# A change to a kernel

A Trainium2 kernel in Tile. Each change is traced through the code before it is run; then its result is given, and at the end why.

## The inputs

The reference program's inputs, by name, type and shape:

~~~text
x: float32 [32, 128, 512]
ctx_2048: float32 [32, 128, 512]
L0_attn_Wq: float32 [512, 512]
L0_attn_Wk: float32 [512, 512]
L0_attn_Wv: float32 [512, 512]
L0_attn_Wo: float32 [512, 512]
L0_xattn_gamma: float32 []
L0_ffn_w1: float32 [2048, 512]
L0_ffn_b1: float32 [2048]
L0_ffn_ln_g: float32 [2048]
L0_ffn_ln_b: float32 [2048]
L0_ffn_w2: float32 [512, 2048]
L0_ffn_b2: float32 [512]
~~~

## The kernel

This version passes the check below. Parts that the changes do not touch are left out, as marked.

~~~python
from contextlib import ExitStack
import heapq
import numpy as np
import concourse.bass as bass
import concourse.tile as tile
from concourse import mybir
from concourse.masks import make_identity
from concourse._compat import with_exitstack
F32 = mybir.dt.float32
F32R = mybir.dt.float32r
BF16 = mybir.dt.bfloat16
FP8 = mybir.dt.float8e4
# ... lines 13 to 16 left out
AX = mybir.AxisListType
PSUM = bass.MemoryType.PSUM
DRAM = bass.MemoryType.DRAM
P = 128
NB = 32
S = 128
D = 512
NH = 16
HD = D // NH
XH = 8
XD = S // XH
DI = 2048
NC = D // P
NI = DI // P
# ... lines 31 to 40 stand in the diff
    c = np.zeros((P, NCONST), np.float32)
    inv = (1.0 / np.float32(10000.0) ** (np.arange(0, HD, 2, dtype=np.float32) / np.float32(HD))).astype(np.float32)
    ang = np.outer(np.arange(S, dtype=np.float32), inv).astype(np.float32).astype(np.float64)
    c[:, COSQ:COSQ + 16] = np.cos(ang) / np.sqrt(HD)
    c[:, SINQ:SINQ + 16] = np.sin(ang) / np.sqrt(HD)
    c[:, COSK:COSK + 16] = np.cos(ang)
    c[:, SINK:SINK + 16] = np.sin(ang)
    return c
# ... lines 49 to 55 stand in the diff
        self.left, self.free_at = 0, 0.0
        self.readers, self.writers = [], []
class Op:
    __slots__ = ("kind", "engine", "cost", "fn", "deps", "bufs", "new", "at", "rel", "prio", "end", "lat")
class Plan:
    LAG = 0.2
    SAME = {"DVE": 0.13, "Pool": 0.1}
    slack = 0.1
# ... lines 64 to 68 left out
    def buf(self, tag, name=None):
        n, hist, count, pool, shape, dtype, ring = self.tags[tag]
        self.tags[tag][2] += 1
        name = name or f"{tag}_{count}"
        def make(k):
            if ring:
                return ring[k % n]
            return pool.tile(list(shape), dtype, tag=tag, name=name, bufs=n)
        return Buf(tag, make)
    def op(self, kind, cost, fn, ins=(), outs=(), prio=0.0, lat=None, rel=0.0, join=False):
        o = Op()
        o.kind, o.engine, o.cost, o.fn, o.end = kind, kind.split(".")[0], cost, fn, None
        o.at, o.prio = prio, prio + self.off.get(kind, self.off.get("Pool" + kind[kind.index("."):], 0.0))
        o.rel = rel
        o.lat = self.LAG if lat is None else lat
        o.deps, o.new = [], []
        o.bufs = list(dict.fromkeys(list(ins) + list(outs)))
        for b in ins:
            o.deps += b.writers
        for b in outs:
            if not b.writers:
                o.new.append(b)
            if not join:
                o.deps += b.writers + b.readers
        o.deps = list(dict.fromkeys(o.deps))
        for b in ins:
            b.readers.append(o)
        for b in outs:
            b.writers.append(o)
        for b in o.bufs:
            b.left += 1
        self.kinds.setdefault(kind, []).append(o)
# ... lines 101 to 103 left out
                if o.at >= at - 1e-6:
                    o.at -= by
                    o.prio -= by
    def start(self, o):
        t = max(self.free.get(o.engine, 0.0), o.rel)
        for d in o.deps:
            if d.end is None:
                return None
            t = max(t, d.end + (self.SAME.get(o.engine, 0.0) if d.engine == o.engine and d.lat <= self.LAG else d.lat))
        for b in o.new:
            n, hist = self.tags[b.tag][:2]
            if len(hist) >= n:
                if hist[-n].left:
                    return None
                t = max(t, hist[-n].free_at + self.LAG)
        return t
    def run(self, then=()):
        then = dict(then)
        self.free = {}
        first = len(self.nc.cur_bb.bb.instructions)
        heads = {k: 0 for k in self.kinds}
        while heads:
            best = None
            for k, i in heads.items():
                o = self.kinds[k][i]
                t = self.start(o)
                if t is not None:
                    key = (int(t / self.slack), o.prio)
# ... lines 132 to 134 left out
            _, t, o = best
            for b in o.new:
                hist = self.tags[b.tag][1]
                b.t = b.make(len(hist))
                hist.append(b)
            o.fn()
            o.end = t + o.cost
            self.free[o.engine] = o.end
            for b in o.bufs:
                b.left -= 1
                b.free_at = max(b.free_at, o.end + (o.lat if o.lat > self.LAG else 0.0))
            heads[o.kind] += 1
            if heads[o.kind] == len(self.kinds[o.kind]):
                del heads[o.kind]
                if o.kind in then:
                    then[o.kind]()
        prev = {}
        for i in list(self.nc.cur_bb.bb.instructions)[first:]:
# ... lines 153 to 159 left out
def decoder_kernel(ctx: ExitStack, tc: tile.TileContext, x, xT, cx, cxT, wqkT, wvT, woT, gamma,
                   w1T, b1, ln_g, ln_b, w2T, b2, cst, out):
    nc = tc.nc
    def pool(stack, name, bufs=1, **kw):
        return stack.enter_context(tc.tile_pool(name=name, bufs=bufs, **kw))
    const = pool(ctx, "const")
# ... lines 166 to 173 stand in the diff
    nc.gpsimd.memset(none, -1.0)
    gam = const.tile([P, 1], F32, tag="gam", name="gam")
    w1q = const.tile([P, NC, DI], FP8, tag="w1q", name="w1q")
    w2q = const.tile([P, NI, D], FP8, tag="w2q", name="w2q")
# ... lines 178 to 186 stand in the diff
        small = pool(st1, "sma")
        ps = pool(st1, "psa", 2, space=PSUM)
        st2 = ExitStack()
        wqkv = pool(st2, "wqkv", side="right")
        pl = Plan(nc, tc, OFF1)
        NB1 = C1['nb']
        cs = wts.tile([P, NCONST], F32, tag="cs", name="cs")
# ... lines 194 to 203 stand in the diff
                                pattern=[[-1, S]], channel_multiplier=1)
        vring = [wts.tile([P, NC * XH, 2 * XD], F32, tag=f"v1{i}", name=f"v1{i}") for i in range(2)]
        for t in vring:
# ... lines 207 to 213 stand in the diff
                ("oh", 2, (P, NC, S), F32R), ("ol", 2, (P, NC, S), F32R), ("ya", 2, (P, D), F32),
                ("x1", 2, (P, D), F32)):
            pl.tag(name, n, pa, shape, dtype)
        pl.tag("v1", 2, ring=vring)
        pl.tag("w", 4, ring=(None,) * 4)
        for name, shape in (("nm", (P, 4)), ("den", (P, 4)), ("rd", (P, 4)), ("st", (P, 6)), ("mv", (P, 2)),
                            ("rsa", (P, 1)), ("rs", (P, 1)), ("nm1", (P, 1)), ("wtot", (P, 1)), ("wsc", (P, 1))):
            pl.tag(name, 4, small, shape)
        for name, n in (("mm", C1['mm']), ("tr", C1['tr']), ("sc", C1['sc']), ("po", C1['po'])):
            pl.tag(name, n, ps, (P, D))
        pl.tag("part", 2, wts, (P, 16))
        def dma(kind, fn, kb, ins=(), outs=(), prio=0.0, rel=0.0):
            pl.op("SP." + kind, max(0.55, kb / 340), fn, ins, outs, prio, 2.2 + kb / 340, rel)
        def split_weight(name, wts, src, cols):
            hi = wts.tile([P, NC, cols], F32R, tag=f"{name}h", name=f"{name}h")
            lo = wts.tile([P, NC, cols], F32R, tag=f"{name}l", name=f"{name}l")
            halves = []
            for j in range(cols // 512):
                sl = slice(j * 512, (j + 1) * 512)
                w = pl.buf("w")
                halves.append(w)
                def part(c, sl=sl, w=w):
                    t = pl.buf("wst")
                    dma("w", lambda: nc.sync.dma_start(t.t, src[:, c, sl]), 262, (), (t,), -1.0)
# ... lines 238 to 241 left out
                    pl.op("DVE.wl", 0.6, lambda: nc.vector.tensor_tensor(
                        lo[:, c, sl], t.t, hi[:, c, sl].bitcast(F32), ALU.subtract), (t,), (w,), -1.0)
                for c in range(NC):
                    part(c)
            return hi, lo, halves
        def en(e):
            return nc.vector if e == "DVE" else nc.gpsimd
        def cp(e):
            return nc.scalar.copy if e == "ACT" else nc.vector.tensor_copy
        XS, ROT, PV, QK, PT, OH, X1 = {}, {}, {}, {}, {}, {}, {}
        def load(b):
            at = b
            XS[b] = xt, xs = pl.buf("xt"), pl.buf("xs")
            dma("x", lambda: nc.sync.dma_start(xt.t, xT[b]), 262, (), (xt,), at, (b - 1.5) * 17.8)
            dma("x", lambda: nc.sync.dma_start(xs.t, x[b]), 262, (), (xs,), at, (b - 0.5) * 17.8)
        def project(kind, pq, parts, w, sl, wb, prio):
            steps = [(a, t, c) for a, t in ((0, 0), (1, 0), (0, 1)) for c in range(NC)]
            m = C1['pc']
            for i in range(0, 12, m):
                def mm(i=i):
                    for k in range(i, i + m):
                        a, t, c = steps[k]
# ... lines 264 to 287 stand in the diff
            pl.op(e + ".ct", 0.4 if e == "DVE" else 1.9, lambda: en(e).tensor_scalar(
                v1.t[:, :, 0:XD], t2.t, 1.0, None, ALU.mult), (t2,), (v1,), at)
            dma("cv", lambda: nc.sync.dma_start(c_d[b], v1.t), 512, (v1,), (), at)
        def stage_q(b):
            at = b
            xt, xs = XS[b]
            xh, xl = pl.buf("xh"), pl.buf("xl")
            e = C1['xhe']
            pl.op(e + ".xh", 0.52 if e == "ACT" else 0.34, lambda: cp(e)(xh.t, xt.t), (xt,), (xh,), at)
            pl.op("Pool.xl", 1.225, lambda: nc.gpsimd.tensor_tensor(xl.t, xt.t, xh.t.bitcast(F32), ALU.subtract),
                  (xt, xh), (xl,), at)
            ROT[b] = []
            for side, (co, so) in enumerate(((COSQ, SINQ), (COSK, SINK))):
                rope(b, side, co, so, xh, xl, at + 0.2 * side)
            pv, v = pl.buf("mm"), pl.buf("v")
            project("qkv", pv, (xh, xl), wv, slice(0, D), wv[2][0], at + 0.4)
            pl.op("ACT.v", 0.48, lambda: nc.scalar.copy(v.t, pv.t), (pv,), (v,), at + 0.4)
            PV[b] = v
        def rope(b, side, co, so, xh, xl, at):
            pq, ra, rb = pl.buf("mm"), pl.buf("ra"), pl.buf("rb")
            project("qkv", pq, (xh, xl), wqk, slice(side * D, (side + 1) * D), wqk[2][side], at)
            cos = cs[:, co:co + 16].unsqueeze(1).to_broadcast([P, 2 * NH, 16])
            sin = cs[:, so:so + 16].unsqueeze(1).to_broadcast([P, NH, 16])
            def products():
                v4 = pq.t.rearrange("p (h t f) -> p h t f", t=2, f=16)
                nc.vector.tensor_tensor(ra.t.rearrange("p h t f -> p (h t) f"),
                                        pq.t.rearrange("p (g f) -> p g f", f=16), cos, ALU.mult)
                nc.vector.tensor_tensor(rb.t[:, :, 0, :], v4[:, :, 1, :], sin, ALU.mult)
                nc.vector.tensor_tensor(rb.t[:, :, 1, :], v4[:, :, 0, :], sin, ALU.mult)
            pl.op("DVE.rope", 1.3, products, (pq,), (ra, rb), at)
            def sums():
                nc.gpsimd.tensor_tensor(ra.t[:, :, 0, :], ra.t[:, :, 0, :], rb.t[:, :, 0, :], ALU.subtract)
                nc.gpsimd.tensor_tensor(ra.t[:, :, 1, :], ra.t[:, :, 1, :], rb.t[:, :, 1, :], ALU.add)
            pl.op("Pool.rope", 1.38, sums, (ra, rb), (ra,), at)
            ROT[b].append(ra)
        def stage_s(b):
            at = b
            qk = []
            for side in range(2):
                def turn(side=side):
                    pt, t, ra = pl.buf("tr"), pl.buf("qkT"), ROT[b][side]
                    def tr():
                        r = ra.t.rearrange("p h t f -> p (h t f)")
                        for c in range(NC):
                            nc.tensor.transpose(pt.t[:, c * P:(c + 1) * P], r[:, c * P:(c + 1) * P], ident)
                    pl.op("PE.qkT", 0.44, tr, (ra,), (pt,), at)
                    e = C1['qke']
                    pl.op(e + ".qkT", 0.48 if e == "ACT" else 0.6, lambda: cp(e)(
                        t.t.rearrange("p a b -> p (a b)"), pt.t), (pt,), (t,), at)
                    qk.append(t)
                turn()
            qT, kT = qk
            PT[b] = []
            def head(h):
                p = at + 0.2 + 0.15 * h
                r = slice(32 * h, 32 * h + 32)
                sc, nm, pr, den, rd = pl.buf("sc"), pl.buf("nm"), pl.buf("pr"), pl.buf("den"), pl.buf("rd")
                def scores():
                    for c in range(NC):
                        nc.tensor.matmul(sc.t[:, c * P:(c + 1) * P], qT.t[r, c, :], kT.t[r, c, :],
                                         start=True, stop=True)
                pl.op("PE.sc", 0.875, scores, (qT, kT), (sc,), p)
                pl.op("DVE.mask", 0.6, lambda: nc.vector.tensor_tensor(
                    pr.t, sc.t.rearrange("p (a b) -> p a b", b=S), cmask.unsqueeze(1).to_broadcast([P, 4, S]), ALU.add),
                    (sc,), (pr,), p)
                pl.op("DVE.nm", 0.6, lambda: nc.vector.tensor_reduce(nm.t, pr.t, AX.X, ALU.max, negate=True),
                      (pr,), (nm,), p)
                def exps():
                    for c in range(NC):
                        nc.scalar.activation(pr.t[:, c, :], pr.t[:, c, :], AF.Exp, bias=nm.t[:, c:c + 1],
                                             accum_out=den.t[:, c:c + 1])
                pl.op("ACT.exp", 1.55, exps, (pr, nm), (pr, den), p)
                pl.op("DVE.rd", 0.1, lambda: nc.vector.reciprocal(rd.t, den.t), (den,), (rd,), p)
                e = C1['pre'][h]
                pl.op(e + ".pr", 0.6 if e == "DVE" else 1.01, lambda: en(e).tensor_tensor(
                    pr.t, pr.t, rd.t.unsqueeze(2).to_broadcast([P, 4, S]), ALU.mult), (pr, rd), (pr,), p)
                p2 = p
                pt, t = pl.buf("tr"), pl.buf("prT")
                def turn():
                    for c in range(NC):
                        nc.tensor.transpose(pt.t[:, c * P:(c + 1) * P], pr.t[:, c, :], ident)
                pl.op("PE.prT", 0.44, turn, (pr,), (pt,), p2)
                e2 = C1['prTe'][h]
                pl.op(e2 + ".prT", 0.48 if e2 == "ACT" else 0.6, lambda: cp(e2)(
                    t.t.rearrange("p a b -> p (a b)"), pt.t), (pt,), (t,), p2)
# ... lines 373 to 375 left out
        def stage_o(b):
            at = b
            po, oh, ol, v = pl.buf("po"), pl.buf("oh"), pl.buf("ol"), PV[b]
            xs = XS[b][1]
            pt = PT[b]
            def weigh():
                for c in range(NC):
                    for h in range(4):
                        n = 4 * c + h
                        nc.tensor.matmul(po.t[32 * h:32 * h + 32, c * P:(c + 1) * P], v.t[:, n * HD:(n + 1) * HD],
                                         pt[h].t[:, c, :], start=True, stop=True)
            pl.op("PE.pv", 1.2, weigh, pt + [v], (po,), at)
            pl.op("ACT.oh", 0.48, lambda: nc.scalar.copy(oh.t.rearrange("p a b -> p (a b)"), po.t), (po,), (oh,), at)
            pl.op("DVE.ol", 0.6, lambda: nc.vector.tensor_tensor(
                ol.t.rearrange("p a b -> p (a b)"), po.t, oh.t.bitcast(F32).rearrange("p a b -> p (a b)"),
                ALU.subtract), (po, oh), (ol,), at)
            py, y, x1 = pl.buf("mm"), pl.buf("ya"), pl.buf("x1")
            project("wo", py, (oh, ol), wo, slice(0, D), wo[2][0], at)
            pl.op("DVE.y", 0.6, lambda: nc.vector.tensor_tensor(y.t, py.t, xs.t, ALU.add), (py, xs), (y,), at)
            st, mv, ra, rs, nm = pl.buf("st"), pl.buf("mv"), pl.buf("rsa"), pl.buf("rs"), pl.buf("nm1")
# ... lines 396 to 399 left out
            def scale():
                nc.gpsimd.tensor_scalar(nm.t, mv.t[:, 0:1], -1.0, None, ALU.mult)
                nc.gpsimd.tensor_scalar(ra.t, mv.t[:, 1:2], 1.0, EPS, ALU.mult, ALU.add)
                nc.gpsimd.tensor_tensor(rs.t, ra.t, nhalf, ALU.pow)
            pl.op("Pool.y", 0.9, scale, (mv,), (nm, ra, rs), at)
            e = C1['lne']
# ... lines 406 to 412 stand in the diff
            def size(j):
                at = (0.5 * k + 0.2 * j / n) * C1['wl']
                t = pl.buf("wst")
                dma("wq", lambda: nc.sync.dma_start(t.t, src[:, j * 512:(j + 1) * 512]), 262, (), (t,), at, (C1["wq"] + at) * 17.8)
                pl.op("ACT.wq", 0.62, lambda: nc.scalar.activation(t.t, t.t, AF.Abs, accum_out=part.t[:, j:j + 1]),
                      (t,), (t, part), at)
            for j in range(n):
                size(j)
            at = (0.5 * k + 0.2) * C1['wl']
            pl.op("DVE.wq", 0.1, lambda: nc.vector.tensor_reduce(tot.t, part.t, AX.X, ALU.add), (part,), (tot,), at)
            pl.op("PE.wq", 0.22, lambda: nc.tensor.matmul(pt.t[:, 0:1], ones, tot.t, start=True, stop=True),
                  (tot,), (pt,), at)
            def scale():
                nc.vector.tensor_scalar(wmean[:, k:k + 1], pt.t[:, 0:1], 1.0 / (D * DI), 1e-5, ALU.mult, ALU.max)
                nc.vector.reciprocal(sc.t, wmean[:, k:k + 1])
                nc.vector.tensor_scalar(wback[:, k:k + 1], wmean[:, k:k + 1], 1e-5, None, ALU.mult)
            pl.op("DVE.wq", 0.33, scale, (pt,), (sc,), at)
            def quant(j):
                at = (0.5 * k + 0.2 + 0.3 * j / n) * C1['wl']
                t = pl.buf("wst")
                dma("wq", lambda: nc.sync.dma_start(t.t, src[:, j * 512:(j + 1) * 512]), 262, (), (t,), at, (C1["wq"] + at) * 17.8)
                pl.op("Pool.wq", 0.76, lambda: nc.gpsimd.tensor_scalar(t.t, t.t, sc.t, MAGIC, ALU.mult, ALU.add),
                      (t, sc), (t,), at)
                def step():
                    nc.vector.tensor_scalar(t.t, t.t, MAGIC, 1.0, ALU.subtract, ALU.min)
                    nc.vector.tensor_scalar(dst[:, j * 512:(j + 1) * 512], t.t, -1.0, None, ALU.max, saturate=False)
                pl.op("DVE.wq", 0.7, step, (t,), (t,), at)
# ... lines 440 to 442 left out
        wqk = split_weight("wqk", wqkv, wqkT, 2 * D)
        wv = split_weight("wv", wqkv, wvT, D)
        wo = split_weight("wo", wts, woT, D)
# ... lines 446 to 452 left out
            stage_s(b)
            stage_o(b)
        pl.slack = C1['slack']
        NQ = CFG['NQ']
        kring, qring = [], []
        def early():
# ... lines 459 to 472 stand in the diff
    pb = pool(ctx, "pb", 2)
    cb = pool(ctx, "cb")
    ps = pool(ctx, "psb", 2, space=PSUM)
    b1_b = cb.tile([P, DI], F32, tag="b1_b", name="b1_b")
    g_b = cb.tile([P, DI], F32, tag="g_b", name="g_b")
    bb_b = cb.tile([P, DI], F32, tag="bb_b", name="bb_b")
    b2_b = cb.tile([P, D], F32, tag="b2_b", name="b2_b")
    magic = cb.tile([P, 1], F32, tag="magic", name="magic")
    nc.gpsimd.memset(magic, MAGIC)
    pl = Plan(nc, tc, OFF2)
    NB2 = CFG['nb']
    NQ = CFG['NQ']
    for name, n, shape, dtype in (
            ("cT", CFG["cT"], (P, NC * XH, 2 * XD), F32),
            ("ex", CFG['ex'], (P, 2, D), F32), ("f", CFG["f"], (P, D), F32), ("num", CFG["num"], (P, D), F32), ("x1", CFG["x1"], (P, D), F32),
            ("rden", CFG["rden"], (P, D), F32), ("x2", CFG["x2"], (P, D), F32), ("x2b", CFG["xb"], (P, D), F32), ("q1", CFG["q1"], (P, D), FP16),
            ("q1T", 2, (P, NC, P), FP16), ("z", CFG["z"], (P, DI), F32), ("q2", 2, (P, DI), FP16),
            ("q2T", CFG["q2T"], (P, NI, P), FP16), ("t1", 1, (P, D), F32)):
        pl.tag(name, n, pb, shape, dtype)
    pl.tag("kp", NQ, ring=kring)
# ... lines 493 to 499 stand in the diff
        pl.tag(name, 4 if shape[1] > 8 else 8, sm2, shape, dtype)
    for name, n, shape in (("mx", CFG["mx"], (P, CFG["mxw"], D)), ("sT", CFG["sT"], (P, CFG["stw"], D)), ("acc", CFG['acc'], (P, D)), ("m", CFG['m'], (P, D))):
        if n:
            pl.tag(name, n, ps, shape)
    pl.tag("F", 3, dram, (XH, 2 * XD, D))
    pl.tag("rd", 3, dram, (XH, D))
    def dma(kind, fn, kb, ins=(), outs=(), prio=0.0, rel=0.0):
        pl.op("SP." + kind, max(0.55, kb / 340), fn, ins, outs, prio, 2.2 + kb / 340, rel)
    consts = []
    for i, (t, src, kb) in enumerate([
            (b1_b, b1, 1048), (b2_b, b2, 262), (g_b, ln_g, 1048), (bb_b, ln_b, 1048)]):
        pl.tag(f"const{i}", 1, ring=(t,))
# ... lines 512 to 590 stand in the diff
        return CFG['last_' + key] if last(b) else CFG[key]
    def bank(b, use):
        t = eng(b, 'bank_' + use)
        v = pl.buf(t)
        return v
    def flat(v):
        t = v.t
        return t if len(t.shape) == 2 else t.rearrange("p a b -> p (a b)")
    def width(b, use):
        t = eng(b, "bank_" + use)
        return CFG[{"mx": "mxw", "sT": "stw"}[t]] if t != "m" else 1
    def cp(e):
        return nc.scalar.copy if e == "ACT" else nc.vector.tensor_copy
    F, SS = {}, {}
    def b2_(b, g):
        at = b + 0.5 * g
        k, q, v, acc, f = K[b, g], Q[b, g], V[b], pl.buf("acc"), pl.buf("f")
# ... lines 608 to 635 stand in the diff
        at += 0.5
        e = CFG['acce']
        pl.op(e + ".acc", 0.5 if e == "ACT" else 0.6, lambda: cp(e)(f.t, acc.t), (acc,), (f,), at)
        if g == 0:
            F[b] = pl.buf("F")
        fd = F[b]
        dma("f", lambda: nc.sync.dma_start(fd.t[4 * g:4 * g + 4].rearrange("h t c -> (h t) c"), f.t), 262,
            (f,), (fd,), at)
    def scaled(e, p, o, v, sl, sc, sh, prio, ins, outs, mv=None):
        w = sl.stop - sl.start
        if e == "ACT":
            nb = pl.buf("nb")
            if mv is None:
                pl.op("Pool." + p, 0.26, lambda: nc.gpsimd.tensor_tensor(nb.t, sh.t, sc.t, ALU.mult), (sh, sc), (nb,), prio)
            else:
                pl.op("Pool." + p, 0.3, lambda: nc.gpsimd.tensor_scalar(nb.t, mv.t[:, 0:1], sc.t, -1.0, ALU.mult, ALU.mult),
                      (mv, sc), (nb,), prio)
            pl.op("ACT." + p, 0.28 + 0.000833 * w, lambda: nc.scalar.activation(
                o.t[:, sl], v.t[:, sl], AF.Identity, scale=sc.t, bias=nb.t), list(ins) + [nb], outs, prio)
        else:
            cost = 0.05 + 0.0006 * w if e == "DVE" else 0.33 + 0.000833 * w
            pl.op(e + "." + p, cost + 0.1, lambda: en(e).tensor_scalar(
                o.t[:, sl], v.t[:, sl], sh.t, sc.t, ALU.add, ALU.mult), ins, outs, prio)
    def layernorm(b, y, o, p, prio, ss=None):
        st, mv, ra, rs, nm = pl.buf("st"), pl.buf("mv"), pl.buf("rsa"), pl.buf("rs"), pl.buf("nm")
# ... lines 661 to 664 left out
        e = eng(b, 'lne')
        def scale():
            nc.gpsimd.tensor_scalar(ra.t, mv.t[:, 1:2], 1.0, EPS, ALU.mult, ALU.add)
            nc.gpsimd.tensor_tensor(rs.t, ra.t, nhalf, ALU.pow)
            if e == "Pool":
                nc.gpsimd.tensor_scalar(nm.t, mv.t[:, 0:1], -1.0, None, ALU.mult)
        pl.op("Pool." + p, 0.9 if e == "Pool" else 0.72, scale, (mv,), (nm, ra, rs) if e == "Pool" else (ra, rs), prio)
        if e == "DVE":
            pl.op("DVE." + p + "n", 0.456, lambda: nc.vector.tensor_scalar(
                o.t, y.t, mv.t[:, 0:1], rs.t, ALU.subtract, ALU.mult), (y, mv, rs), (o,), prio)
        else:
            scaled(e, p + "n", o, y, slice(0, D), rs, nm, prio, (y, nm, rs) if e == "Pool" else (y, mv, rs), (o,),
                   mv)
        if ss is not None:
            pl.op("Pool." + p, 0.33, lambda: nc.gpsimd.tensor_scalar(ss.t, mv.t[:, 1:2], rs.t, rs.t, ALU.mult, ALU.mult),
                  (mv, rs), (ss,), prio)
    def en(e):
        return nc.vector if e == "DVE" else nc.gpsimd
    def rsqrt(src, mul, add, v, ra, rs, p, prio):
        def fn():
            nc.gpsimd.tensor_scalar(ra.t, src(), mul, add, ALU.mult, ALU.add)
            nc.gpsimd.tensor_tensor(rs.t, ra.t, nhalf, ALU.pow)
        pl.op("Pool." + p, 0.73, fn, (v,), (ra, rs), prio)
    def final(b):
        at = b
        f = F.pop(b)
        den, num, x1, rd, rden = pl.buf("den"), pl.buf("num"), pl.buf("x1"), pl.buf("rd"), pl.buf("rden")
        dma("fd", lambda: nc.sync.dma_start(den.t, f.t[:, XD, :].rearrange("h (a c) -> h a c", c=32)), 16, (f,), (den,), at)
        dma("fn", lambda: nc.sync.dma_start(num.t, f.t[:, 0:XD, :]), 262, (f,), (num,), at)
        dma("fx", lambda: nc.sync.dma_start(x1.t, x1_d[b]), 262, (), (x1,), at, 30.0 * b + 15.0)
        def recip():
            nc.vector.reciprocal(den.t, den.t)
            nc.vector.tensor_scalar(den.t, den.t, gam, None, ALU.mult)
        pl.op("DVE.rd", 0.5, recip, (den,), (den,), at)
        dma("fr", lambda: nc.sync.dma_start(rd.t.rearrange("h (a c) -> (h a) c", c=32), den.t), 16, (den,), (rd,), at)
        dma("fb", lambda: nc.sync.dma_start(rden.t, rd.t.unsqueeze(1).to_broadcast([XH, XD, D])), 262, (rd,), (rden,), at)
        X2[b] = x2 = pl.buf("x2")
        e0 = eng(b, "y0e")
        pl.op(e0 + ".y", 0.62 if e0 == "DVE" else 1.225, lambda: en(e0).tensor_tensor(num.t, num.t, rden.t, ALU.mult), (num, rden), (num,), at)
        e = eng(b, 'ye')
        pl.op(e + ".y", 0.62 if e == "DVE" else 1.225, lambda: en(e).tensor_tensor(num.t, num.t, x1.t, ALU.add),
              (num, x1), (num,), at)
        SS[b] = pl.buf("ssv") if CFG["ssv"] else None
        layernorm(b, num, x2, "y", at, SS[b])
    def scales(b, ss, am, n, k, c, dq, p, prio):
        ra, rs, top = pl.buf("rsa"), pl.buf("rs"), pl.buf("top")
        on_dve = eng(b, 'sce') == "DVE"
        def root():
            nc.gpsimd.tensor_scalar(ra.t, ss.t, 1e-10 / n, 1e-10 * EPS, ALU.mult, ALU.add)
            nc.gpsimd.tensor_tensor(rs.t, ra.t, nhalf, ALU.pow)
            nc.gpsimd.tensor_tensor(ra.t, ra.t, rs.t, ALU.mult)
        pl.op("Pool." + p, 0.9, root, (ss,), (ra, rs), prio)
        def fn():
            e = nc.vector if on_dve else nc.gpsimd
            e.tensor_scalar(top.t, am.t, ra.t, 1.0 / 127.0, ALU.max, ALU.mult)
            if on_dve:
                nc.vector.reciprocal(c.t, top.t)
            else:
                nc.gpsimd.tensor_tensor(c.t, top.t, none, ALU.pow)
            e.tensor_scalar(dq.t, top.t, wback[:, k:k + 1], rs.t, ALU.mult, ALU.mult)
        pl.op(f"{'DVE' if on_dve else 'Pool'}.{p}m", 0.46 if on_dve else 1.1, fn, (am, ra, rs), (top, c, dq), prio)
    Z = {}
    def steps(mode, p, o, v, c, t, prio, ins, w):
        if mode[0] == "m":
            e = {"a": "ACT", "d": "DVE", "p": "Pool"}[mode[1]]
            def fn():
                if e == "ACT":
                    nc.scalar.activation(t.t, v.t, AF.Identity, scale=c.t, bias=magic)
                else:
                    en(e).tensor_scalar(t.t, v.t, c.t, MAGIC, ALU.mult, ALU.add)
# ... lines 735 to 741 left out
        while lo < len(mode):
# ... lines 743 to 746 left out
            def fn(e=e, sl=sl):
                i = o.t.bitcast(I16)[:, sl]
                if e == "ACT":
                    nc.scalar.activation(i, v.t[:, sl], AF.Copy, scale=c.t)
                else:
                    nc.vector.tensor_scalar(i, v.t[:, sl], c.t, None, ALU.mult)
# ... lines 753 to 755 left out
    def up_(b):
        at = b
# ... lines 758 to 771 left out
        pl.op(e4 + ".x2b", 0.62 if e4 == "DVE" else 1.225, lambda: en(e4).tensor_tensor(x2b.t, x2.t, b2_b, ALU.add), (x2, consts[-3]), (x2b,), at)
        pl.op("SP.q1T", 0.75, lambda: nc.sync.dma_start_transpose(q1T.t, q1.t), (q1,), (q1T,), at, 2.7)
        z, zs, nmu = pl.buf("z"), pl.buf("zs"), pl.buf("nmu")
        W = width(b, "z")
        def up(n):
            pz = bank(b, "z")
            sl = slice(n * 512, (n + W) * 512)
            def mm():
# ... lines 780 to 790 left out
        at = bs[-1]
# ... lines 792 to 797 left out
        bufs = [v for z in zz for v in z[:2]]
        pl.op("ACT.gelu", (2.56 if last(bs[-1]) else 3.84) + 3.7 * len(bs), gelu, bufs, bufs, at)
    def down_(b):
        at = b
        z, zs, nmu, x2b = Z.pop(b)
        zm = eng(b, 'zm')
        parts = len(zm)
# ... lines 805 to 807 left out
        q2, ra, rs, zv = pl.buf("q2"), pl.buf("rsa"), pl.buf("rs"), pl.buf("ss")
# ... lines 809 to 822 left out
                pl.op(e + kind, 0.148 + 0.0021 * w if e == "Pool" else 0.05 + 0.00105 * w, lambda: en(e).tensor_tensor(
                    t(), t(), other[:, sl], op), src, (zc,), at)
# ... lines 825 to 845 left out
        at = b
# ... lines 847 to 854 left out
        py = bank(b, "py")
        def down(n):
            def mm():
# ... lines 858 to 880 left out
    pl.slack = CFG['slack']
    pl.boost(NB2 - CFG["tb2"], CFG["boost"])
    end = pl.run()
def kernel(x, ctx_2048, L0_attn_Wq, L0_attn_Wk, L0_attn_Wv, L0_attn_Wo, L0_xattn_gamma,
# ... lines 885 to 887 left out
    def rows(w):
# ... lines 889 to 894 left out
    wq, wk = np.asarray(L0_attn_Wq)[split], np.asarray(L0_attn_Wk)[split]
# ... lines 896 to 924 left out
~~~

## The check

Each version is built for the chip and then run in the instruction-level simulator with its race detector on. The run must end, and the outputs must be finite and agree with the reference within bounds. A version can fail by a data race, a semaphore race, a deadlock, NaN or inf, wrong values, a read of memory that it has not written, or a refusal by the build. The simulator fills memory that was never written with NaN and refuses most reads of bytes that still belong to an earlier tile. Tile gives a tile its slot at its first write; tiles of one tag take their slots in the order in which the code first writes them, while other ready work may be reordered; a deadlock over slots is found when the kernel is built.

## Change 1, to the kernel above

~~~diff
--- before.py
+++ after.py
@@ -31,10 +31,9 @@
 EPS = 1e-5
 MAGIC = 12582912.0
 NEG = -1e30
-Q_PARTS = (0, 1, 2, 0, 1, 0)
-K_PARTS = (0, 0, 0, 1, 1, 2)
-NPR = 6 * XD
-NROW = NPR + 3
+NPR = 3 * XD
+NROW = NPR + 1
+HALF = 64
 COSQ, SINQ, COSK, SINK = 0, 16, 32, 48
 NCONST = 64
 def constants():
@@ -49,7 +48,7 @@
 CFG = dict(y0e='Pool', x2be='Pool', q2T=1, q1=2, tb2=5, boost=1.0, bank_mT='mx', bank_q1T='m', bank_z='m', bank_q2T='mx', bank_py='m', early=5, gm=1, ssv=1, NQ=4, cT=3, f=2, num=1, x1=2, rden=2, x2=2, nb=32, mx=3, sT=3, acc=1, m=1, ex=8, mTe='DVE', acce='ACT', q1e='ACT', q2e='ACT', mse='Pool', lne='Pool', ye='Pool', sce='Pool', mxw=1, stw=1, pair=1, z=3, xb=3, slack=0.126, last_mse='DVE', last_lne='DVE', last_ye='Pool', last_sce='DVE', last_y0e='Pool', last_bank_mT='sT', last_bank_q1T='m', last_bank_z='m', last_bank_q2T='mx', last_bank_py='sT', zm='APPP', last_zm='F', q1m='mp', q2m='ad', last_q1m='mp', last_q2m='d')
 OFF2 = {'Pool.zt': 32.97, 'Pool.zb': 10.12, 'SP.q1T': -33.89, 'SP.q2T': -25.03, 'SP.const': 8.3, 'x.kq': 7.58, 'SP.v': 6.3, 'PE.mx': 32.55, 'DVE.mx': 46.29, 'Pool.ms': -11.15, 'PE.mT': -51.04, 'DVE.mT': -18.04, 'SP.m': -65.66, 'PE.sT': -34.55, 'ACT.ex': -64.48, 'PE.pv': 35.35, 'ACT.acc': -108.33, 'SP.f': 28.74, 'SP.fd': 34.31, 'SP.fn': -21.32, 'SP.fx': -30.95, 'DVE.rd': -5.27, 'SP.fr': -64.53, 'SP.fb': -9.3, 'Pool.y': -5.46, 'DVE.y': -83.63, 'DVE.c1': 49.52, 'Pool.c1': -87.98, 'Pool.x2b': 9.33, 'PE.c1': 38.82, 'DVE.z': -130.28, 'ACT.gelu': 43.8, 'DVE.nmu': -9.46, 'ACT.sq': 102.74, 'Pool.zn': 16.77, 'ACT.sq2': 71.51, 'DVE.am2': 94.88, 'Pool.c2': -54.15, 'DVE.q2': -34.78, 'PE.c2': 62.57, 'DVE.c3': 95.97, 'Pool.c3': -68.79, 'SP.out': -62.35, 'SP.kq': 54.02, 'DVE.zn': 19.87, 'DVE.q2a': -3.2, 'DVE.ms': 82.72, 'DVE.zb': 34.45, 'ACT.q2a': 7.79, 'Pool.q1a': -75.82, 'DVE.q1': 41.56, 'Pool.yn': 0.05, 'Pool.c1m': 7.06, 'ACT.zt': -9.94, 'Pool.c2m': -14.95, 'Pool.c3n': 10.85, 'DVE.yn': 22.22, 'DVE.c1m': 4.44, 'DVE.c2m': -7.16, 'DVE.c3n': 10.04}
 OFF1 = {'SP.x': 3.12, 'SP.cx': 4.72, 'SP.ct': 8.52, 'SP.cv': -13.69, 'SP.cs': -11.87, 'ACT.cs': 2.7, 'DVE.cs': 25.9, 'DVE.ct': 10.41, 'PE.qkT': -39.01, 'DVE.qkT': -7.36, 'PE.sc': -16.57, 'DVE.mask': 34.8, 'DVE.nm': -47.02, 'ACT.exp': 5.85, 'DVE.rd': -15.34, 'Pool.pr': -13.29, 'DVE.pr': 28.52, 'PE.prT': 2.36, 'ACT.prT': -3.06, 'DVE.prT': 14.25, 'Pool.x1': -14.6, 'Pool.xs': 0.3, 'PE.pv': -2.1, 'ACT.oh': -9.63, 'DVE.ol': -7.39, 'PE.wo': 4.68, 'DVE.y': -11.41, 'Pool.y': -9.68, 'SP.x1': -7.64, 'ACT.xs': 13.17, 'DVE.xs': 21.5, 'SP.xs': -7.93, 'SP.wq': 17.35, 'DVE.wq': 12.04, 'PE.wq': 1.17, 'ACT.wq': 1.99, 'Pool.wq': 24.28, 'SP.w': -53.54, 'ACT.w': 11.91, 'DVE.wl': 21.09, 'DVE.w': -38.83, 'Pool.xl': 20.71, 'PE.qkv': 0.45, 'DVE.rope': -1.68, 'Pool.rope': -29.92, 'ACT.v': -15.97, 'ACT.xh': -44.41, 'Pool.cs': -9.71}
-C1 = dict(xs=4, pr=5, prT=7, ra=3, qkT=4, sp=3, spr=2, xhe='ACT', lne='Pool', s1e='Pool', s2e='ACT', cxl=-0.5, wq=3.0, nb=32, wst=4, mm=3, tr=3, sc=1, po=1, pc=4, spe='DVE', cte='DVE', qke='DVE', pre=['DVE', 'Pool', 'Pool', 'Pool'], prTe=['DVE', 'ACT', 'ACT', 'ACT'], wl=24.0, slack=0.02)
+C1 = dict(xs=4, pr=5, prT=7, ra=3, qkT=4, sp=3, xhe='ACT', lne='Pool', cxl=-0.5, wq=3.0, nb=32, wst=4, mm=3, tr=3, sc=1, po=1, pc=4, cs_hi='ACT', cs_lo='Pool', xs_hi='ACT', xs_lo='DVE', cte='DVE', qke='DVE', pre=['DVE', 'Pool', 'Pool', 'Pool'], prTe=['DVE', 'ACT', 'ACT', 'ACT'], wl=24.0, slack=0.02)
 class Buf:
     def __init__(self, tag, make):
         self.tag, self.make, self.t = tag, make, None
@@ -166,8 +165,6 @@
     dram = pool(ctx, "dram", 1, space=DRAM)
     ident = const.tile([P, P], F32, tag="ident", name="ident")
     make_identity(nc, ident)
-    identb = const.tile([P, P], BF16, tag="identb", name="identb")
-    nc.vector.tensor_copy(identb, ident)
     nhalf = const.tile([P, 1], F32, tag="nhalf", name="nhalf")
     nc.gpsimd.memset(nhalf, -0.5)
     none = const.tile([P, 1], F32, tag="none", name="none")
@@ -178,9 +175,19 @@
     wmean = const.tile([P, 2], F32, tag="wmean", name="wmean")
     wback = const.tile([P, 2], F32, tag="wback", name="wback")
     x1_d = [dram.tile([P, D], F32, tag=f"x1d{b}", name=f"x1d{b}") for b in range(NB)]
-    q_d = [dram.tile([6, XD, XH, D], BF16, tag=f"qd{b}", name=f"qd{b}") for b in range(NB)]
+    q_d = [dram.tile([2, XD, XH, D], F32, tag=f"qd{b}", name=f"qd{b}") for b in range(NB)]
     c_d = [dram.tile([P, NC * XH, 2 * XD], F32, tag=f"cd{b}", name=f"cd{b}") for b in range(NB)]
-    k_d = [dram.tile([6, XD, XH, D], BF16, tag=f"kd{b}", name=f"kd{b}") for b in range(NB)]
+    k_d = [dram.tile([2, XD, XH, D], F32, tag=f"kd{b}", name=f"kd{b}") for b in range(NB)]
+    def fetch(t, d, g, keys):
+        rows = t.bitcast(F32).rearrange("(p r) j c -> p r j c", p=2)
+        src = d[:, :, 4 * g:4 * g + 4, :].rearrange("s t (p j) c -> p (s t) j c", p=2)
+        for p in range(2):
+            if keys:
+                nc.sync.dma_start(rows[p, 0:XD], src[p, 0:XD])
+                nc.sync.dma_start(rows[p, XD:NPR], src[p])
+            else:
+                nc.sync.dma_start(rows[p, 0:2 * XD], src[p])
+                nc.sync.dma_start(rows[p, 2 * XD:NPR], src[p, 0:XD])
     with ExitStack() as st1:
         wts = pool(st1, "wts")
         pa = pool(st1, "pa", 2)
@@ -194,10 +201,8 @@
         nc.sync.dma_start(cs, cst)
         ones = wts.tile([P, P], F32, tag="ones", name="ones")
         nc.gpsimd.memset(ones, 1.0)
-        oneb = wts.tile([P, 3 * 4 * D // P], BF16, tag="oneb", name="oneb")
-        nc.gpsimd.memset(oneb, 1.0)
-        ones_d = dram.tile([3, 4, D], BF16, tag="ones", name="ones_d")
-        nc.sync.dma_start(ones_d.rearrange("s h c -> (s h c)").rearrange("(p n) -> p n", p=P), oneb)
+        ones_d = dram.tile([1, 2, D], F32, tag="ones", name="ones_d")
+        nc.sync.dma_start(ones_d.rearrange("s h c -> (s h c)").rearrange("(p n) -> p n", p=P), ones[:, 0:2 * D // P])
         cmask = wts.tile([P, S], F32, tag="cmask", name="cmask")
         nc.gpsimd.memset(cmask, 0.0)
         nc.gpsimd.affine_select(out=cmask, in_=cmask, compare_op=ALU.is_ge, fill=NEG, base=0,
@@ -207,7 +212,7 @@
             nc.gpsimd.memset(t[:, :, XD:], 1.0)
         for name, n, shape, dtype in (
                 ("xt", 2, (P, NC, S), F32), ("xs", C1["xs"], (P, D), F32), ("wst", C1['wst'], (P, 512), F32),
-                ("sp", C1["sp"], (P, 3, D), BF16), ("spr", C1["spr"], (P, D), F32), ("cx", 2, (P, D), F32),
+                ("sp", C1["sp"], (P, 2, D), F32R), ("cx", 2, (P, D), F32),
                 ("ct", 2, (P, NC * XH, XD), F32), ("xh", 2, (P, NC, S), F32R), ("xl", 2, (P, NC, S), F32R),
                 ("ra", C1["ra"], (P, NH, 2, 16), F32), ("rb", 2, (P, NH, 2, 16), F32), ("v", 2, (P, D), F32),
                 ("qkT", C1["qkT"], (P, NC, S), F32), ("pr", C1["pr"], (P, 4, S), F32), ("prT", C1["prT"], (P, 4, S), F32),
@@ -264,24 +269,20 @@
                         nc.tensor.matmul(pq.t, parts[a].t[:, c, :], w[t][:, c, sl], start=k == 0, stop=k == 11)
                 used = [parts[0]] + ([parts[1]] if i + m > 4 else [])
                 pl.op("PE." + kind, 0.216 * m, mm, used + [wb], (pq,), prio)
-        def split3(kind, v, dst, parts, prio):
-            sp, r = pl.buf("sp"), pl.buf("spr")
-            e = C1['spe']
+        def split2(kind, v, dst, prio):
+            sp = pl.buf("sp")
+            e, e1 = C1[kind + '_hi'], C1[kind + '_lo']
             pl.op(f"{e}.{kind}", 0.48 if e == "ACT" else 0.34, lambda: cp(e)(sp.t[:, 0, :], v.t), (v,), (sp,), prio)
-            e1, e2 = C1['s1e'], C1['s2e']
-            pl.op(f"{e1}.{kind}", 0.6 if e1 == "DVE" else 1.225, lambda: en(e1).tensor_tensor(
-                r.t, v.t, sp.t[:, 0, :], ALU.subtract), (v, sp), (r,), prio)
-            pl.op(f"{e2}.{kind}", 0.52 if e2 == "ACT" else 0.34, lambda: cp(e2)(sp.t[:, 1, :], r.t), (r,), (sp,), prio)
-            pl.op(f"DVE.{kind}", 0.6, lambda: nc.vector.tensor_tensor(sp.t[:, 2, :], r.t, sp.t[:, 1, :], ALU.subtract),
-                  (r, sp), (sp,), prio)
-            for s, k in enumerate(parts):
-                dma(kind, lambda s=s, k=k: nc.sync.dma_start(dst[s].rearrange("t h c -> h t c"), sp.t[:, k, :]), 131,
+            pl.op(f"{e1}.{kind}l", 0.6 if e1 == "DVE" else 1.225, lambda: en(e1).tensor_tensor(
+                sp.t[:, 1, :], v.t, sp.t[:, 0, :].bitcast(F32), ALU.subtract), (v, sp), (sp,), prio)
+            for s in range(2):
+                dma(kind, lambda s=s: nc.sync.dma_start(dst[s].rearrange("t h c -> h t c"), sp.t[:, s, :].bitcast(F32)), 262,
                     (sp,), (), prio)
         def context(b):
             at = b
             t = pl.buf("cx")
             dma("cx", lambda: nc.sync.dma_start(t.t, cx[b]), 262, (), (t,), at, (b - C1["cxl"]) * 17.8)
-            split3("cs", t, k_d[b], K_PARTS, at)
+            split2("cs", t, k_d[b], at)
             t2, v1 = pl.buf("ct"), pl.buf("v1")
             dma("ct", lambda: nc.sync.dma_start(t2.t, cxT[b]), 262, (), (t2,), at, (b - C1["cxl"]) * 17.8)
             e = C1['cte']
@@ -406,7 +407,7 @@
             pl.op(e + ".x1", 0.46 if e == "DVE" else 0.76, lambda: en(e).tensor_scalar(
                 x1.t, y.t, nm.t, rs.t, ALU.add, ALU.mult), (y, nm, rs), (x1,), at)
             dma("x1", lambda: nc.sync.dma_start(x1_d[b], x1.t), 262, (x1,), (), at)
-            split3("xs", x1, q_d[b], Q_PARTS, at)
+            split2("xs", x1, q_d[b], at)
         def quantize_weights(k, src, dst):
             n = NC * DI // 512
             part, tot, sc, pt = pl.buf("part"), pl.buf("wtot"), pl.buf("wsc"), pl.buf("tr")
@@ -459,14 +460,15 @@
             st2.close()
             qk = pool(ctx, "qk", side="right")
             for i in range(NQ):
-                k = qk.tile([NROW, 4, D], BF16, tag=f"kp{i}", name=f"kp{i}")
-                q = qk.tile([NROW, 4, D], BF16, tag=f"qp{i}", name=f"qp{i}")
+                k = qk.tile([P, 2, D], F32R, tag=f"kp{i}", name=f"kp{i}")
+                q = qk.tile([P, 2, D], F32R, tag=f"qp{i}", name=f"qp{i}")
                 kring.append(k)
                 qring.append(q)
-                nc.sync.dma_start(k[NPR:NROW], ones_d)
-                for t, d in ((k, k_d), (q, q_d))[:2 if i < min(CFG['early'], NQ) else 0]:
-                    nc.sync.dma_start(t[0:NPR], d[i // 2][:, :, 4 * (i % 2):4 * (i % 2) + 4, :].rearrange(
-                        "s t h c -> (s t) h c"))
+                for p in range(2):
+                    nc.sync.dma_start(k[HALF * p + NPR:HALF * p + NROW].bitcast(F32), ones_d)
+                if i < min(CFG['early'], NQ):
+                    fetch(k, k_d[i // 2], i % 2, True)
+                    fetch(q, q_d[i // 2], i % 2, False)
         end = pl.run({"PE.qkv": early})
     nc.sync.dma_start(gam, gamma.partition_broadcast(P))
     sm2 = pool(ctx, "smb")
@@ -493,7 +495,7 @@
     pl.tag("qp", NQ, ring=qring)
     pl.tag("zq", 64, ring=[None] * 64)
     for name, shape, dtype in (
-            ("mt", (P, 16 * CFG["gm"]), F32), ("ms", (P, 3, 16 * CFG["gm"]), BF16), ("mr", (P, 16 * CFG["gm"]), F32), ("mT", (48 * CFG["gm"], P), BF16),
+            ("mt", (P, 16), F32), ("mT", (16, P), F32R),
             ("den", (P, 32), F32), ("st", (P, 6), F32), ("mv", (P, 2), F32), ("rsa", (P, 1), F32),
             ("rs", (P, 1), F32), ("ss", (P, 1), F32), ("am", (P, 1), F32), ("c", (P, 1), F32), ("dq", (P, 1), F32),
             ("top", (P, 1), F32), ("nm", (P, 1), F32), ("nb", (P, 1), F32), ("ssv", (P, 1), F32), ("zs", (P, 2), F32), ("nmu", (P, 1), F32)):
@@ -512,79 +514,47 @@
         consts.append(pl.buf(f"const{i}"))
         dma("const", lambda t=t, src=src: nc.sync.dma_start(t, src.partition_broadcast(P)), kb, (), (consts[-1],), 1.0,
             24.0 + 5.0 * i)
-    def bf(buf):
-        return flat(buf).bitcast(BF16)
     Q, K, V, X2 = {}, {}, {}, {}
     def load(b):
         at = b
         for g in range(2):
             K[b, g], Q[b, g] = k, q = pl.buf("kp"), pl.buf("qp")
-            h = slice(4 * g, 4 * g + 4)
-            first = 2 * b + g < min(CFG['early'], NQ)
-            def fetch(t, d, h=h, first=first):
-                if not first:
-                    nc.sync.dma_start(t.t[0:NPR], d[b][:, :, h, :].rearrange("s t h c -> (s t) h c"))
-            if first:
+            if 2 * b + g < min(CFG['early'], NQ):
                 pl.op("x.kq", 0.0, lambda: None, outs=(k, q), prio=-100.0, lat=0.0)
                 continue
-            dma("kq", lambda k=k, fetch=fetch: fetch(k, k_d), 393, outs=(k,), prio=at, rel=30.0 * b - 40.0)
-            dma("kq", lambda q=q, fetch=fetch: fetch(q, q_d), 393, outs=(q,), prio=at, rel=30.0 * b - 40.0)
+            dma("kq", lambda k=k, g=g: fetch(k.t, k_d[b], g, True), 393, outs=(k,), prio=at, rel=30.0 * b - 40.0)
+            dma("kq", lambda q=q, g=g: fetch(q.t, q_d[b], g, False), 393, outs=(q,), prio=at, rel=30.0 * b - 40.0)
         V[b] = v = pl.buf("cT")
         dma("v", lambda: nc.sync.dma_start(v.t, c_d[b]), 512, outs=(v,), prio=at + 0.5, rel=30.0 * b)
-    MT = {}
     def b1_(b, g):
         at = b + 0.5 * g
-        k, q = K[b, g], Q[b, g]
-        GM = CFG['gm']
-        if g % GM == 0:
-            MT[b] = pl.buf("mt")
-        mt, o = MT[b], 16 * (g % GM)
-        W = CFG['mxw']
-        def unit(h, qc):
-            sc = pl.buf("mx")
-            p = at + 0.5 * (4 * h + qc) / 16
+        k, q, mt = K[b, g], Q[b, g], pl.buf("mt")
+        def unit(j, qc):
+            scs = [pl.buf("mx") for _ in range(2)]
+            p = at + 0.5 * (4 * j + qc) / 8
             def scores():
-                for j in range(W):
-                    nc.tensor.matmul(sc.t[:, j, :], q.t[0:NPR, h, (qc + j) * P:(qc + j + 1) * P], k.t[0:NPR, h, :],
-                                     start=True, stop=True)
-            pl.op("PE.mx", 0.225 * W, scores, (q, k), (sc,), p)
-            i = o + 4 * h + qc
-            pl.op("DVE.mx", 0.064 + 0.534 * W, lambda: nc.vector.tensor_reduce(mt.t[:, i:i + W], sc.t, AX.X, ALU.max),
-                  (sc,), (mt,), p, join=True)
-        for h in range(4):
-            for qc in range(0, NC, W):
-                unit(h, qc)
-        if g % GM == GM - 1:
-            shift(b, range(g - GM + 1, g + 1), mt, at + 0.5)
-    def shift(b, gs, mt, at):
-        ms, mr, mT, pt = pl.buf("ms"), pl.buf("mr"), pl.buf("mT"), bank(b, 'mT')
-        n = 16 * len(gs)
-        def parts_v():
-            nc.vector.tensor_scalar(ms.t[:, 0, :], mt.t, -1.0, None, ALU.mult)
-            nc.vector.scalar_tensor_tensor(mr.t, mt.t, -1.0, ms.t[:, 0, :], ALU.mult, ALU.subtract)
-            nc.vector.tensor_copy(ms.t[:, 1, :], mr.t)
-            nc.vector.tensor_tensor(ms.t[:, 2, :], mr.t, ms.t[:, 1, :], ALU.subtract)
-        def parts_p():
-            nc.gpsimd.tensor_scalar(ms.t[:, 0, :], mt.t, -1.0, None, ALU.mult)
-            nc.gpsimd.tensor_tensor(mr.t, mt.t, ms.t[:, 0, :], ALU.add)
-            nc.gpsimd.tensor_scalar(ms.t[:, 1, :], mr.t, -1.0, None, ALU.mult)
-            nc.gpsimd.tensor_tensor(mr.t, mr.t, ms.t[:, 1, :], ALU.add)
-            nc.gpsimd.tensor_scalar(ms.t[:, 2, :], mr.t, -1.0, None, ALU.mult)
-        if eng(b, 'mse') == "DVE":
-            pl.op("DVE.ms", 0.75, parts_v, (mt,), (ms, mr), at)
-        else:
-            pl.op("Pool.ms", 1.45, parts_p, (mt,), (ms, mr), at)
-        pl.op("PE.mT", 0.06, lambda: nc.tensor.transpose(
-            bf(pt)[0:3 * n, 0:P], ms.t.rearrange("p a b -> p (a b)"), identb), (ms,), (pt,), at)
-        pl.op(f"{CFG['mTe']}.mT", 0.16, lambda: cp(CFG['mTe'])(mT.t, bf(pt)[0:3 * n, 0:P]), (pt,), (mT,), at)
-        def store(i, q):
-            def fn():
-                for s in range(3):
-                    nc.sync.dma_start(q.t[NPR + s:NPR + s + 1].rearrange("p h (a c) -> p (h a) c", c=P),
-                                      mT.t[n * s + 16 * i:n * s + 16 * i + 16])
-            pl.op("SP.m", 1.5, fn, (mT,), (q,), at, 2.2)
-        for i, g in enumerate(gs):
-            store(i, Q[b, g])
+                for h, sc in enumerate(scs):
+                    r = slice(HALF * h, HALF * h + NPR)
+                    nc.tensor.matmul(flat(sc), q.t[r, j, qc * P:(qc + 1) * P], k.t[r, j, :], start=True, stop=True)
+            pl.op("PE.mx", 0.3, scores, (q, k), scs, p)
+            for h, sc in enumerate(scs):
+                i = 8 * h + 4 * j + qc
+                pl.op("DVE.mx", 0.598, lambda sc=sc, i=i: nc.vector.tensor_reduce(
+                    mt.t[:, i:i + 1], flat(sc), AX.X, ALU.max), (sc,), (mt,), p, join=True)
+        for j in range(2):
+            for qc in range(NC):
+                unit(j, qc)
+        shift(b, q, mt, at + 0.5)
+    def shift(b, q, mt, at):
+        mT, pt = pl.buf("mT"), bank(b, 'mT')
+        pl.op("PE.mT", 0.12, lambda: nc.tensor.transpose(flat(pt)[0:16, 0:P], mt.t, ident), (mt,), (pt,), at)
+        pl.op("DVE.mT", 0.2, lambda: nc.vector.tensor_scalar(mT.t, flat(pt)[0:16, 0:P], -1.0, None, ALU.mult),
+              (pt,), (mT,), at)
+        def fn():
+            for p in range(2):
+                nc.sync.dma_start(q.t[HALF * p + NPR:HALF * p + NROW].bitcast(F32).rearrange("p j (a c) -> p (j a) c", c=P),
+                                  mT.t[8 * p:8 * p + 8].bitcast(F32))
+        pl.op("SP.m", 1.1, fn, (mT,), (q,), at, 2.2)
     def last(b):
         return b >= NB2 - CFG['tb2']
     def eng(b, key):
@@ -608,28 +578,24 @@
         def unit(lc):
             exs = []
             p = at + 0.5 * lc / NC
-            SW = CFG['stw']
-            def half(hp):
+            def pair(j):
                 ex = pl.buf("ex")
                 exs.append(ex)
-                for j in range(0, 2, SW):
-                    quarter(hp, j, ex)
-            def quarter(hp, j, ex):
-                sc = pl.buf("sT")
+                scs = [pl.buf("sT") for _ in range(2)]
                 def scores():
-                    for i in range(SW):
-                        h = 2 * hp + j + i
-                        nc.tensor.matmul(sc.t[:, i, :], k.t[:, h, lc * P:(lc + 1) * P], q.t[:, h, :],
-                                         start=True, stop=True)
-                pl.op("PE.sT", 0.22 * SW, scores, (k, q), (sc,), p)
-                pl.op("ACT.ex", 0.052 + 0.426 * SW, lambda: nc.scalar.activation(
-                    ex.t[:, j:j + SW, :], sc.t, AF.Exp, scale=1.0 / XD ** 0.5), (sc,), (ex,), p, join=True)
-            half(0)
-            half(1)
+                    for h, sc in enumerate(scs):
+                        r = slice(HALF * h, HALF * h + NROW)
+                        nc.tensor.matmul(flat(sc), k.t[r, j, lc * P:(lc + 1) * P], q.t[r, j, :], start=True, stop=True)
+                pl.op("PE.sT", 0.3, scores, (k, q), scs, p)
+                for h, sc in enumerate(scs):
+                    pl.op("ACT.ex", 0.478, lambda h=h, sc=sc: nc.scalar.activation(
+                        ex.t[:, h, :], flat(sc), AF.Exp, scale=1.0 / XD ** 0.5), (sc,), (ex,), p, join=True)
+            pair(0)
+            pair(1)
             def weigh():
                 for h in range(4):
                     nc.tensor.matmul(acc.t[32 * h:32 * h + 32, :], v.t[:, XH * lc + 4 * g + h, :],
-                                     exs[h // 2].t[:, h % 2, :], start=lc == 0, stop=lc == NC - 1)
+                                     exs[h % 2].t[:, h // 2, :], start=lc == 0, stop=lc == NC - 1)
             pl.op("PE.pv", 0.95, weigh, exs + [v], (acc,), p)
         for lc in range(NC):
             unit(lc)
~~~

### Trace

1. Hunks in diff order.
   - Constants: `NPR` 96→48, `NROW` 99→49, new `HALF` 64.
   - `C1`: split engines renamed to `cs_hi/cs_lo/xs_hi/xs_lo`.
   - `identb` and `oneb` removed.
   - `q_d`/`k_d` become `[2, 16, 8, 512]` F32; new `fetch`.
   - `ones_d` becomes `[1, 2, 512]` F32.
   - Tag `sp` becomes `(P, 2, D)` F32R; `spr` is gone.
   - `split3` becomes `split2`.
   - Ring tiles become `[P, 2, D]` F32R.
   - `ms`, `mr` dropped; `mT` is `(16, P)` F32R.
   - `load`, `b1_`, `shift` and the scores in `b2_` rewritten; one PE op now first-writes two `mx` or two `sT` buffers.

2. Is the split legal and complete?
   - `"cs"` picks ACT for the high part and Pool for the low; `"xs"` picks ACT and DVE. Kinds become `ACT.cs`, `Pool.csl`, `ACT.xs`, `DVE.xsl`; a missing offset falls to 0.0.
   - The high part is a copy into F32R. The low part subtracts `sp.t[:, 0, :].bitcast(F32)` into F32R, the same operand form as `xh`/`xl`.
   - The second op lists `sp` as input and output, so it depends on the first; each DMA depends on both. Both slices are written before the stores.
   - The DMA source is bitcast to F32 and the target is F32, so no cast reaches the SP queue. The Trainium skill ties DMA casts to GpSimd.

3. Do the fetched rows pair correctly?
   - `src` is `p (s t) j c`: 2, 32, 2, 512. The `(s t)` merge holds, since 16 steps of `t` equal one step of `s`.
   - Keys: rows 0:16 take `src[p, 0:16]` (hi), rows 16:48 take all 32 (hi, lo). Result: hi, hi, lo.
   - Queries: rows 0:32 are hi, lo; rows 32:48 are hi.
   - The products are hh, h·lo and lo·h; only lo·lo is lost, which is the set `project` also uses. Values close.
   - Partition addressing: `rows[p, a:b]` begins at 64p+a, and dim 0 steps one row.

4. Row 48 and row 112, first trip.
   - `k[HALF*p+48 : HALF*p+49]` receives `ones_d`, shape `[1, 2, 512]` on both sides. `ones_d` is filled from `ones[:, 0:8]`, 128×8 = 1024 values, and `ones` is memset two lines above.
   - Later key fetches write 0:48 only, so the ones remain in all four ring tiles.
   - Query row 48 is written by `SP.m`. `PE.mx` uses `NPR` rows and does not read it; `PE.sT` uses `NROW` rows and depends on `q`'s writers. Rows 49 to 63 are never read.

5. Shift indices.
   - Columns are `i = 8*h + 4*j + qc`: h=0, j=0, qc=0 gives 0; h=1, j=0, qc=2 gives 10; h=1, j=1, qc=3 gives 15. All 16 are written.
   - The transpose gives 16 rows of 128. Rows 8p..8p+7 go to `p (j a) c`, local index 4j+a, which agrees.
   - `mT` is rounded to F32R, but the same shift enters numerator and denominator of a query, so it cancels.
   - The transpose's input, identity and output are all F32, as in phase 1's `turn`.

6. Head order.
   - The local head in half p, slot j is 2p+j. `pair(j)` writes `ex.t[:, h, :]` with h the half.
   - `weigh` reads `exs[h % 2].t[:, h // 2, :]`: head 2 reads j=0, half 1; head 3 reads j=1, half 1. Correct.

7. PSUM and row tiles.
   - Tile rows start at 0 and 64 with K of 48 or 49, inside 64 rows each. The Trainium skill (PSUM page) warns that two row tiles writing one bank × quadrant collide.
   - Each of the pair has its own `pl.buf`, hence its own bank. Banks: mx 3 + sT 3 + acc 1 + m 1 = 8. Two live tiles do not share one, and reuse waits on the reader. No collision.

8. Space.
   - `sp` plus `spr` were 9+4 = 13 KiB and become 12. Ring tiles stay at 4 KiB per partition.
   - `mT` grows by 256 bytes × 4; `ms` and `mr` fall by 640 bytes and `identb` by 256. Net growth is about 128 bytes, so no sum is formed.

9. Does `Plan.start` handle two new buffers of one tag?
   - `for b in o.new` tests `hist[-n].left` with the same `hist` both times, so the second buffer's predecessor is untested.
   - First trip for `mx`, n=3: unit 0 makes buffers 0 and 1. Unit 1 sees a history of length 2, tests nothing, and makes 2 and 3. Buffer 3 needs a fourth slot.
   - `PE.mx` of unit 1 may be emitted near 0.3, while the first `DVE.mx` can start only near 0.5. The write of buffer 3 can thus precede the read of buffer 0 in code.
   - Tile holds that matmul until an older tile is released, and the release covers later accessors too. This is a stall, not a stale read: no data race follows.

10. Can the stall close a cycle?
   - Middle trip: unit n tests buffer 2n-3, and its second buffer takes the place of 2n-2, whose `DVE.mx` may still be unemitted.
   - A cycle needs a DVE instruction emitted between unit n and `DVE.mx(2n-2)` that waits for a PE instruction emitted after unit n, with per-engine order fixed. The loop that begins `prev = {}` may fix that order; its body is left out.
   - When `DVE.mx(2n-3)` ends at T, `DVE.mx(2n-2)` is ready at T and unit n only at T+0.2, so the reader usually comes first.
   - If lower-priority-number DVE work runs at T, unit n comes first. A dependent of a later `PE.c1` is ready only after that matmul group and its lag, so DVE would have to stay on other work well past T+1. `DVE.mx` has offset 46.29, so this is not excluded.
   - For `sT`, `ACT.ex` has offset -64.48 and only `ACT.acc` (-108.33) outranks it among the ACT phase-2 offsets. `acc` follows a `PE.pv` normally emitted before the newer scores. A cycle there would need that `pv` delayed past them.
   - Last trip: with `last_bank_py='sT'`, a history A, B, X tests A and leaves B, an `ex` reader, as the untested one. The following pair tests X.
   - No cycle is exhibited on the printed lines; the possibility stays open.

11. Removed names. No printed line uses `identb`, `oneb`, `ms`, `mr`, `spr`, `bf` or `MT` after the change. `width`, `mxw` and `stw` remain defined, and both widths are 1, so `flat` gives `[P, 512]`.

12. Weighing. Values, shapes, initialisation, banks and space close. The one open fault is a possible slot deadlock from the double first write, which depends on the emission order. The riskiest new access is the second `mx` tile of unit 1, held safe by Tile's slot release and by `DVE.mx(0)` depending only on an earlier matmul. The forecast is a pass, with deadlock the chief alternative.

Verdict before the run: it passes the check (chance of passing: 70 in 100).

### Result

The version deadlocked.

~~~text
DeadlockException: Deadlock detected!
Tile sT_115_9437 (needed by I-9439, InstMatmult from kernel.py::588) is waiting for a slot of tag 'sT' of pool 'psb' (bufs=3); all of that tag's slots are held by sT_112_9429, sT_113_9430, sT_114_9436.
If the tiles on a line above must be live at the same time, raise bufs= for their tag or give some of them another tag.
  line 887, in kernel: with tile.TileContext(nc) as tc:
~~~

## Trying a fix

Steps 9 and 10 found it, there for `sT` as for `mx`. `sT_114` replaced the tested `sT_111`; `sT_115` needed the slot of `sT_112`, never tested. `start` must test one older `hist` entry per new buffer of a tag; that serves both tags and keeps the pairs.

~~~diff
--- before.py
+++ after.py
@@ -110,10 +110,13 @@
                 return None
             t = max(t, d.end + (self.SAME.get(o.engine, 0.0) if d.engine == o.engine and d.lat <= self.LAG else d.lat))
+        seen = {}
         for b in o.new:
             n, hist = self.tags[b.tag][:2]
-            if len(hist) >= n:
-                if hist[-n].left:
+            i = len(hist) + seen.get(b.tag, 0) - n
+            seen[b.tag] = seen.get(b.tag, 0) + 1
+            if i >= 0:
+                if hist[i].left:
                     return None
-                t = max(t, hist[-n].free_at + self.LAG)
+                t = max(t, hist[i].free_at + self.LAG)
         return t
     def run(self, then=()):
~~~

With a history ending at `sT_113`, the next pair now waits in the plan until `sT_111` and `sT_112` have no accessor left, so both slots' readers precede the new writes in code. Two new buffers against three slots never index past `hist`. No memory is added. The emission order changes, which could leave the plan without a ready operation or expose a value fault that the build hid; both look less likely than a pass. Chance of passing: 83 in 100.

The patched version passed the check.

The pass confirms that counting each new buffer of a tag removes the reported deadlock; it does not show the full cycle, and the patched version was not run on a chip. The patch cures the fault for the check and keeps the paired matmuls. It gives up emitting a pair before the second replaced tile's accesses. A request for more buffers than a tag has slots would index past `hist`; no printed operation makes one.

## Why change 1 failed

The rule sits in `start`: a first write may be emitted only after every access to the tile that it replaces has been emitted. `hist` does not grow inside the `for b in o.new:` loop, so `hist[-n]` is the right entry for one new buffer of a tag only. Before the change, `quarter` and the old `unit` asked for one buffer per operation, which kept these lines safe.

On a chip. The build stops while the instructions are being ordered, so no program exists and nothing reaches a chip.

The trace in hindsight. Step 9 found the gap, "the second buffer's predecessor is untested", but called the effect "a stall, not a stale read". Step 10 left the cycle open, and said that for `sT` it "would need that `pv` delayed past them".

The printed offsets make such a delay plausible: `PE.pv` has 35.35 against -34.55 for `PE.sT`, and the lower priority number wins within one time bucket. Step 10 followed `ACT.acc` as the operation that could sit in front of the exp. It did not ask whether `ACT.ex` itself waits for a later `PE.pv` through the eight `ex` buffers, of which each `unit` takes two. That is the likely closing edge; neither the message nor the pass names it. It also needs the matmuls to keep their planned order on their engine, which the loop that begins `prev = {}` may impose; its body is left out.

Step 12 then judged the early trip of `mx` as the riskiest access, though step 10 had left later trips of both tags open.

One space figure of step 8 is wrong. By `4 if shape[1] > 8 else 8`, `ms`, whose `shape[1]` is 3, has eight slots. Padding aside, `ms` and `mr` therefore free 768 + 256 = 1024 bytes and not 640. With `identb`, the net is a fall of 256 bytes, not a growth of 128. This has no part in the deadlock.

To carry over. When a change makes one planned op first-write two or more buffers of the same tag, check that the planner's slot test counts each of them; if it does not, follow the untested tile's reader through everything it waits for, inputs, slots and earlier work on its engine, to ops queued behind the writer.
